# A change to a kernel

A Trainium2 kernel in raw Bass. Each change is traced through the code before it is run; then its result is given, and at the end why.

## The inputs

From the reference program:

~~~python
kernel_name = 'mk_xattn_seq_d4_seqx_r4_3291c4'
~~~

The reference program's inputs, by name, type and shape:

~~~text
x: float32 [16, 128, 256]
ctx_768: float32 [16, 128, 192]
mask_BxS2_if1: int32 [16, 128]
L0_xattn_ln1_g: float32 [256]
L0_xattn_ln1_b: float32 [256]
L0_xattn_a1_Wq: float32 [256, 1024]
L0_xattn_a1_Wk: float32 [256, 1024]
L0_xattn_a1_Wv: float32 [256, 1024]
L0_xattn_a1_Wo: float32 [1024, 256]
L0_xattn_a1_bo: float32 [256]
L0_xattn_ln2_g: float32 [256]
L0_xattn_ln2_b: float32 [256]
L0_xattn_a2_Wq: float32 [256, 1024]
L0_xattn_a2_Wk: float32 [192, 1024]
L0_xattn_a2_Wv: float32 [192, 1024]
L0_xattn_a2_Wo: float32 [1024, 256]
L0_xattn_a2_bo: float32 [256]
L0_xattn_ln3_g: float32 [256]
L0_xattn_ln3_b: float32 [256]
L0_xattn_ff_Wp: float32 [256, 2048]
L0_xattn_ff_bp: float32 [2048]
L0_xattn_ff_Wo: float32 [1024, 256]
L0_xattn_ff_bo: float32 [256]
L1_xattn_Wq: float32 [256, 2048]
L1_xattn_Wk: float32 [192, 2048]
L1_xattn_Wv: float32 [192, 2048]
L1_xattn_Wo: float32 [2048, 256]
L1_xattn_gamma: float32 [256]
L1_xattn_beta: float32 [256]
L2_xattn_Wq: float32 [256, 1024]
L2_xattn_Wk: float32 [192, 1024]
L2_xattn_Wv: float32 [192, 1024]
L2_xattn_Wo: float32 [1024, 256]
L2_xattn_bo: float32 [256]
L2_xattn_gamma: float32 [256]
L2_xattn_beta: float32 [256]
L3_xattn_Wq1: float32 [256, 1024]
L3_xattn_Wk1: float32 [256, 1024]
L3_xattn_Wv1: float32 [256, 1024]
L3_xattn_Wo1: float32 [1024, 256]
L3_xattn_bo1: float32 [256]
L3_xattn_Wq2: float32 [256, 1024]
L3_xattn_Wk2: float32 [192, 1024]
L3_xattn_Wv2: float32 [192, 1024]
L3_xattn_Wo2: float32 [1024, 256]
L3_xattn_bo2: float32 [256]
L3_xattn_Wp: float32 [256, 2048]
L3_xattn_bp: float32 [2048]
L3_xattn_W2: float32 [1024, 256]
L3_xattn_b2: float32 [256]
L3_xattn_g1: float32 [256]
L3_xattn_be1: float32 [256]
L3_xattn_g2: float32 [256]
L3_xattn_be2: float32 [256]
L3_xattn_g3: float32 [256]
L3_xattn_be3: float32 [256]
~~~

## The kernel

This version passes the check below. Parts that the changes do not touch are left out, as marked.

~~~python
from contextlib import ExitStack
import concourse.bass as bass
from concourse import mybir
ALU = mybir.AluOpType
ACT = mybir.ActivationFunctionType
F32 = mybir.dt.float32
F32R = mybir.dt.float32r
I32 = mybir.dt.int32
AX_X = mybir.AxisListType.X
P = 128
B = 16
D = 256
# ... lines 13 to 20 left out
GROUPS = B // 2
GT = 2 * P
# ... lines 23 to 26 left out
SELF, CROSS, FF, L1 = "self", "cross", "ff", "l1"
KIND = [SELF, CROSS, FF, L1, CROSS, SELF, CROSS, FF]
LAST = len(KIND) - 1
L1PH = KIND.index(L1)
# ... lines 31 to 46 left out
HIDDEN_BIAS = {2: "L0_xattn_ff_bp", 7: "L3_xattn_bp"}
Q_SCALE = [HD ** -0.5, HD ** -0.5, None, None, 1.0, HD ** -0.5, HD ** -0.5, None]
V_SCALE = [1.0, 1.0, None, None, HD ** -0.5, 1.0, 1.0, None]
UNITS = 4
# ... lines 51 to 59 stand in the diff
    return ph <= LAST and KIND[ph] in (SELF, CROSS)
LOOP = 2
def later(ph, g, left, n):
    return (ph, g + n) if left >= n else (ph + 1, n - left - 1)
def projected(ph, g, left):
    after = later(ph, g, left, 1)
    return after if attends(ph) and attends(after[0]) else None
def prepared(ph, g, left):
    if attends(ph):
        after = later(ph, g, left, 2)
        return after if attends(after[0]) or left == 1 else None
    if KIND[ph] == L1:
        return (ph, g + 2) if left >= 2 else None if left else (ph + 1, 0)
# ... lines 73 to 88 stand in the diff
    if KIND[ph] == L1:
# ... lines 90 to 99 stand in the diff
for _p in range(LAST + 1):
    G_BASE.append(_n + opening_uses(_p))
    _n = G_BASE[-1] + (GROUPS - 2) * body_uses(_p, LOOP) + body_uses(_p, 1) + body_uses(_p, 0)
G_BASE.append(_n)
assert all(n % 2 == 0 for n in G_BASE)
def uses_before(ph, g):
    if isinstance(g, int) and g == GROUPS - 1:
        return G_BASE[ph] + (GROUPS - 2) * body_uses(ph, LOOP) + body_uses(ph, 1)
    return G_BASE[ph] + g * body_uses(ph, LOOP)
def halves_before(ph, g):
    if isinstance(g, int):
        return uses_before(ph, g) // 2
    return G_BASE[ph] // 2 + g * (body_uses(ph, LOOP) // 2)
def quads_before(ph, g):
    return GROUPS * before(QUADS, ph) + g * QUADS[ph]
def quads_behind(ph, g):
    return quads_before(ph, g) + QUADS[ph]
def o_before(ph, g):
# ... lines 118 to 123 stand in the diff
    return 2 * norms_before(ph, 0 if KIND[ph] == L1 else g)
def build(nc, t, out):
    with ExitStack() as ctx:
        def sb(name, shape, dt=F32):
            return ctx.enter_context(nc.sbuf_tensor(name, shape, dt))
        def sem(name):
            return ctx.enter_context(nc.semaphore(name))
        X = sb("X", [P, B, D])
        XB = sb("XB", [P, 2, D])
        WAh, WAl = sb("WAh", [P, 6 * CH], F32R), sb("WAl", [P, 6 * CH], F32R)
        WBh, WBl = sb("WBh", [P, 2 * CH], F32R), sb("WBl", [P, 2 * CH], F32R)
        raw = sb("raw", [P, 8 * CH])
        big = sb("big", [P, 8 * CH])
        Oh, Ol = sb("Oh", [P, 2 * CH], F32R), sb("Ol", [P, 2 * CH], F32R)
        hTh, hTl = sb("hTh", [P, 2, GT], F32R), sb("hTl", [P, 2, GT], F32R)
        hTf = sb("hTf", [P, 2, GT])
        cRaw = sb("cRaw", [P, 2, 2 * P])
        cTh, cTl = sb("cTh", [P, 2, GT], F32R), sb("cTl", [P, 2, GT], F32R)
        Z = sb("Z", [P, 2, D])
        Pr = sb("Pr", [P, 4, 4 * P])
        PT = sb("PT", [P, 2, 4 * P])
        ident = sb("ident", [P, P])
        bo_rows = sb("bo_rows", [P, 9, D])
        norm_cols = sb("norm_cols", [P, len(NORMS), 2, 2])
# ... lines 148 to 159 left out
        GE, Uf = Pr[:, :, 0:GT], Pr[:, :, GT:2 * GT]
        TT = big[:, 8 * GT:20 * GT].rearrange("p (m n) -> p m n", m=12)
        cA = big[:, 20 * GT:21 * GT]
        cB = big[:, 21 * GT:23 * GT].rearrange("p (b e n) -> p b e n", b=2, e=2)
        cU = big[:, 0:2 * GT].rearrange("p (b n) -> p b n", b=2)
        R1, R2, R3 = sb("R1", [P, 2, D]), sb("R2", [P, 2, D]), sb("R3", [P, 2, D])
        mask_row = big[0:1, 24 * GT:24 * GT + B * P].bitcast(I32)
        mask_tile = WBh[:, 12 * P:12 * P + GT]
# ... lines 168 to 185 left out
        params_loaded = sem("params_loaded")
        first_loaded = [sem(f"first_loaded_{w}") for w in "qkvo"]
        raw_loaded = sem("raw_loaded")
        big_loaded = sem("big_loaded")
# ... lines 190 to 195 stand in the diff
        second_split = sem("second_split")
        cb_zeroed = sem("cb_zeroed")
        wa_rounded, wa_split = sem("wa_rounded"), sem("wa_split")
        wb_rounded, wb_split = sem("wb_rounded"), sem("wb_split")
        g_full = sem("g_full")
        m_full, merged = sem("m_full"), sem("merged")
        g_drained = [sem("g_drained0"), sem("g_drained1")]
# ... lines 203 to 206 left out
        cu_copied = sem("cu_copied")
# ... lines 208 to 232 left out
        def rows_of(ph):
            w = [t[n] for n in WEIGHTS[ph]]
            if KIND[ph] == FF:
# ... lines 236 to 238 left out
            if KIND[ph] == L1:
# ... lines 240 to 245 left out
            for n in (1, 2):
                to = raw[:, 2 * n * CH:(2 * n + 2) * CH].rearrange("p (c n) -> p c n", c=2)
                if KIND[ph] == SELF:
# ... lines 249 to 254 left out
        RAW_DMAS = [{SELF: 4, CROSS: 8, FF: 2, L1: 4}[k] for k in KIND]
# ... lines 256 to 261 left out
        def stacked(ph, c):
            return KIND[ph] == CROSS and c in (3, 5)
        PARAMS = 2
        def gh_due(ph, g, tiles):
            return GROUPS * 8 * sum(k == FF for k in KIND[:ph]) + 8 * g + tiles
        def o_parts(O, o):
            return O[:, :].rearrange("p (b n) -> p b n", b=2)[:, :, o * GT:(o + 1) * GT]
        def product_parts(W, n):
# ... lines 270 to 274 left out
                return [(to[:, :, h * P:(h + 1) * P], of[:, :, 0:P]),
                        (to[:, :, CH + h * DB:CH + (h + 1) * DB], of[:, :, P:DC])]
            at = 2 * NA + H1 * D + (h // 2) * D
            parts = [(W[:, 2 * NA + h * D:2 * NA + (h + 1) * D], ps[:, 0:D])]
# ... lines 279 to 284 stand in the diff
        def opens(g):
            return isinstance(g, int) and g == 0
        def opened(count):
            return not (isinstance(count, int) and count == 0)
        def groups(eng, body, ph, first=True):
            if first:
                body(ph, 0, LOOP)
            with eng.Fori(1, GROUPS - 2) as g:
                body(ph, g, LOOP)
            body(ph, GROUPS - 2, 1)
            body(ph, GROUPS - 1, 0)
        @block.sync
        def _(sp):
            def load_weights(ph):
                for to, src in rows_of(ph):
                    sp.dma_start(to, src).then_inc(raw_loaded, 16)
            def load_context(ph, g):
                n = context_preps_before(ph, g)
                src = t["ctx_768"][bass.ds(2 * g, 2), :, :].rearrange("b p n -> p b n")
                if ph == L1PH and not opens(g):
# ... lines 305 to 320 stand in the diff
                                 X[:, bass.ds(2 * g, 2), :]).then_inc(stored, 16)
            xs = t["x"].rearrange("b p n -> p b n")
            sp.dma_start(X[:, 0:2, :], xs[:, 0:2, :]).then_inc(x_loaded, 16)
            for n, ((to, src), loaded) in enumerate(zip(rows_of(0), first_loaded)):
                sp.dma_start(to, src).then_inc(loaded, 16)
                if n == 1:
                    sp.dma_start(X[:, 2:4, :], xs[:, 2:4, :]).then_inc(x_second_loaded, 16)
# ... lines 328 to 334 stand in the diff
                    if KIND[ph] != L1:
                        sp.wait_ge(wa_split, wa_due(ph, A_CHUNKS[ph]))
                        sp.wait_ge(wb_split, wb_due(ph, B_CHUNKS[ph]))
                    load_weights(ph + 1)
                if ph + 1 == L1PH:
                    sp.wait_ge(m_full, merges_before(ph, 0))
                    sp.dma_start(raw_v1[:, 0, :], t["L1_xattn_Wv"][0:P, :]).then_inc(big_loaded, 16)
                    sp.dma_start(raw_v1[0:DB, 1, :], t["L1_xattn_Wv"][P:DC, :]).then_inc(big_loaded, 16)
                    sp.dma_start(raw_v1[DB:P, 1, :], t["L1_xattn_Wv"][P:DC, :]).then_inc(big_loaded, 16)
                    sp.dma_start(raw_o1, t["L1_xattn_Wo"].rearrange("(c p) n -> p c n", p=P)).then_inc(big_loaded, 16)
                if ph == L1PH:
                    load_context(ph, 0)
                    sp.wait_ge(pre_turned, H1)
                    load_weights(ph + 1)
                    sp.wait_ge(pre_full, 2 * H1)
                    sp.dma_start(mask_row, t["mask_BxS2_if1"].rearrange("b n -> (b n)").unsqueeze(0)).then_inc(mask_loaded, 16)
                groups(sp, body, ph, not attends(ph))
            sp.wait_ge(stored, 16 * GROUPS)
        @block.gpsimd
        def _(pool):
# ... lines 355 to 368 left out
            def body(ph, g, left):
# ... lines 370 to 372 left out
                if KIND[ph] != L1:
                    if opened(merges_before(ph, g)):
                        pool.wait_ge(merged, merges_before(ph, g))
                    if ph == L1PH + 1:
                        pool.wait_ge(post_done, B if left == 0 else B - 2)
                    pool.tensor_tensor(XB[:, :, :], X[:, bass.ds(2 * g, 2), :],
                                       bo_rows[:, ph:ph + 1, :].to_broadcast([P, 2, D]), ALU.add).then_inc(xb_ready, 1)
                if KIND[ph] == FF:
                    for m in range(8):
                        pool.wait_ge(gh_done, gh_due(ph, g, m + 1))
                        pool.tensor_tensor(Ol[:, m * GT:(m + 1) * GT], Uf[:, m % 4, :],
                                           Oh[:, m * GT:(m + 1) * GT].bitcast(F32), ALU.subtract).then_inc(gl_done, 1)
# ... lines 385 to 396 left out
        def _(act):
# ... lines 398 to 407 left out
            def turn_x_batch(ph, b, use, k):
                act.wait_ge(g_full, use + 1)
                x_part(ph, b, psG[k])
            def x_part(ph, b, ps):
                if KIND[ph] == L1:
                    act.activation(hTh[:, :, b * P:(b + 1) * P], ps[:, 0:GT].rearrange("p (c n) -> p c n", c=2),
                                   ACT.Copy).then_inc(x_turned, 1)
                    return
                for c in range(2):
# ... lines 417 to 436 stand in the diff
                for h in range(4):
                    ins = act.activation(Pr[:, i % 4, h * P:(h + 1) * P], scores[:, h * P:(h + 1) * P], ACT.Exp,
                                         bias=negmax[:, i % 4, h:h + 1], accum_out=esum[:, i % 4, h:h + 1])
                ins.then_inc(exp_done, 1)
# ... lines 441 to 444 left out
            def drain_q(ph, u, use, k=0):
                act.wait_ge(g_full, use + 1)
                act.activation(Q[:, 2 * u:2 * u + 2, :], psG[k][:, :].rearrange("p (f n) -> p f n", f=2),
                               ACT.Copy, scale=Q_SCALE[ph]).then_inc(g_drained[k], 1)
# ... lines 449 to 451 left out
            def drain_k(u, use):
                act.wait_ge(g_full, use + 1)
                act.activation(K[:, 2 * u:2 * u + 2, :], psG[1][:, :].rearrange("p (f n) -> p f n", f=2),
                               ACT.Copy).then_inc(g_drained[1], 1)
            def drain_v(ph, half, use):
                act.wait_ge(g_full, use + 1)
                act.activation(V[:, 1, half * 512:(half + 1) * 512], psG[1][:, :], ACT.Copy,
                               scale=V_SCALE[ph]).then_inc(g_drained[1], 1)
            def project(ph, use):
                for u in range(4):
# ... lines 462 to 464 left out
                    if ph and u != 1:
                        act.wait_ge(g_full, G_BASE[ph] - opening_uses(ph))
# ... lines 467 to 469 left out
                if KIND[ph] == CROSS:
                    turn_second(ph)
                drain_k(3, use + 7)
                for i in range(3):
                    exps(ph, 0, i, psS[i])
# ... lines 475 to 481 stand in the diff
                    drain_v(ph, 1, use + 11)
            def attention(ph, g, left):
                ub, proj, nxt = uses_before(ph, g), projected(ph, g, left), prepared(ph, g, left)
                p0 = 12 if proj else 0
                for u in range(2):
                    if proj and opens(g):
# ... lines 488 to 495 left out
                    elif proj and left == 0:
# ... lines 497 to 504 left out
                    elif proj:
# ... lines 506 to 521 left out
                if left == 1:
                    act.wait_ge(raw_loaded, raw_due(ph + 1))
                    act.wait_ge(g_full, ub + 8)
# ... lines 525 to 532 left out
                if proj:
                    exps(*proj, 0, psS[0])
                    exps(*proj, 1, psS[1])
                    drain_v(proj[0], 1, ub + 11)
# ... lines 537 to 544 stand in the diff
                nxt, ub = prepared(ph, g, left), uses_before(ph, g)
                bias = hid_cols[:, list(HIDDEN_BIAS).index(ph), :]
                if opens(g):
                    act.wait_ge(params_loaded, 16 * PARAMS)
                def gate(m):
# ... lines 550 to 552 left out
                    act.activation(GE[:, m % 4, :], hidden_ps[m % 4][:, GT:2 * GT], ACT.Gelu,
                                   bias=bias[:, 8 + m:9 + m]).then_inc(gelu_done, 1)
                def round_hidden(m):
                    act.wait_ge(hidden_done, gh_due(ph, g, m + 1))
                    act.activation(Oh[:, m * GT:(m + 1) * GT], Uf[:, m % 4, :], ACT.Copy).then_inc(gh_done, 1)
                if opens(g):
# ... lines 559 to 570 left out
            def reassociated(ph, g, left):
                nxt, ub, qb = prepared(ph, g, left), uses_before(ph, g), quads_before(ph, g)
                at = l1_order(left).index
                def round_u(i):
# ... lines 575 to 578 left out
                    act.activation(U[:, CH + j * GT:CH + (j + 1) * GT], psO[1][:, 0:GT], ACT.Copy).then_inc(o_rounded, 1)
# ... lines 580 to 597 left out
                if left == 0:
                    for c in range(3):
                        round_chunk(ph + 1, c)
                    turn_x_batch(nxt[0], 0, ub + at("X0"), 1)
                if left:
# ... lines 603 to 611 stand in the diff
                if left:
# ... lines 613 to 619 stand in the diff
            def drain_t(u, use, k):
                act.wait_ge(g_full, use + 1)
                act.activation(TT[:, 2 * u:2 * u + 2, :], psG[k][:, :].rearrange("p (m n) -> p m n", m=2),
                               ACT.Copy, scale=D1 ** -0.5).then_inc(g_drained[k], 1)
# ... lines 624 to 628 left out
            bodies = {SELF: attention, CROSS: attention, FF: mlp, L1: reassociated}
# ... lines 630 to 635 left out
            for ph in range(len(KIND)):
                if KIND[ph] == L1:
# ... lines 638 to 643 left out
                                act.wait_ge(pre_full, n - 1)
                            act.activation(Pr[:, 2 * s, :], psS[s][:, :], ACT.Copy).then_inc(pre_q, 1)
                        if n >= 1:
                            round_product(n - 1)
# ... lines 648 to 654 stand in the diff
                    exps(ph, 0, 0, l1_ps[0])
                if attends(ph) and opening_uses(ph):
                    project(ph, G_BASE[ph] - context_uses(ph) - 12)
                groups(act, bodies[KIND[ph]], ph)
        @block.vector
        def _(dve):
            def moments_part(step, done, st, m, y, a, c, e, n):
# ... lines 662 to 666 left out
                elif n == 1:
# ... lines 668 to 671 left out
                elif n == 2:
                    dve.wait_ge(step, done + 6)
                    dve.tensor_tensor(e, c[:, 0, :], c[:, 1, :], ALU.add).then_inc(step, 1)
                elif n == 3:
                    dve.wait_ge(step, done + 7)
                    dve.tensor_scalar(a[:, 0, :].bitcast(I32), e.bitcast(I32), 1, None, ALU.logical_shift_right).then_inc(step, 1)
                elif n == 4:
                    dve.wait_ge(step, done + 8)
                    dve.tensor_scalar(y[:, 0, :].bitcast(I32), a[:, 0, :].bitcast(I32), -1.0, MAGIC, ALU.mult, ALU.add).then_inc(step, 1)
                else:
# ... lines 682 to 685 left out
                    elif at == 1:
# ... lines 687 to 690 left out
            def norm_part(ph, g, n):
                done = LN_STEPS * norms_before(ph, g)
                if KIND[ph] == L1:
                    if n == 0:
                        for b in range(2):
                            dve.tensor_copy(Z[:, b:b + 1, :], X[:, bass.ds(2 * g + b, 1), :]).then_inc(z_ready, 1)
                elif n == 0:
                    for b in range(2):
                        dve.bn_stats(stats[:, b, :], X[:, bass.ds(2 * g + b, 1), :].rearrange("p b n -> p (b n)")).then_inc(ln_step, 1)
                elif n < NORM_PARTS - 1:
                    moments_part(ln_step, done + 2, stats, means[:, :], rstd, sa, sc, ve[:, :], n - 1)
                else:
                    dve.wait_ge(ln_step, done + LN_STEPS)
                    for b in range(2):
                        dve.tensor_scalar(Z[:, b:b + 1, :], X[:, bass.ds(2 * g + b, 1), :], means[:, b:b + 1], rstd[:, 3, b:b + 1],
# ... lines 706 to 709 left out
            def turn_x_batch(ph, g, b, use, k):
                dve.wait_ge(g_full, use + 1)
                x_low(ph, g, b, psG[k]).then_inc(g_drained[k], 1)
# ... lines 713 to 715 left out
            def x_low(ph, g, b, ps):
                r, done = 2 * (GROUPS * ph + g), 4 * norms_before(ph, g)
                cols = slice(b * P, (b + 1) * P)
                dve.wait_ge(x_turned, r + b + 1)
                if KIND[ph] == L1:
                    return dve.tensor_tensor(hTl[:, :, cols], ps[:, 0:GT].rearrange("p (c n) -> p c n", c=2),
# ... lines 722 to 728 left out
            def turn_c_batch(ph, g, b, use, k):
                ps, cols = psG[k], slice(b * P, (b + 1) * P)
                dve.wait_ge(g_full, use + 1)
                dve.wait_ge(c_turned, 2 * context_preps_before(ph, g) + b + 1)
                if KIND[ph] == L1:
                    dve.tensor_copy(cB[0:DB, b, 0, :], ps[0:DB, P:2 * P])
                    dve.tensor_copy(cB[DB:P, b, 1, :], ps[DB:P, P:2 * P]).then_inc(g_drained[k], 1)
                else:
                    dve.tensor_tensor(cTl[:, :, cols], ps[:, 0:GT].rearrange("p (c n) -> p c n", c=2),
                                      cTh[:, :, cols].bitcast(F32), ALU.subtract).then_inc(g_drained[k], 1)
            def turn_x(ph, g, first):
                for b in range(2):
                    turn_x_batch(ph, g, b, first[0] + b, (first[1] + b) % 2)
            def turn_c(ph, g, first):
                for b in range(2):
                    turn_c_batch(ph, g, b, first[0] + b, (first[1] + b) % 2)
            def copy_context(g):
                if not opens(g):
                    dve.wait_ge(pv_done, quads_before(L1PH, g))
                dve.tensor_copy(cU[:, :, 0:DC], cRaw[:, :, 0:DC]).then_inc(cu_copied, 1)
            def maxima(ph, g, i, scores):
                dve.reduce_max(negmax[:, i % 4, :], scores, AX_X, negate=True).then_inc(max_ready, 1)
            def score_maxima(ph, g, i):
                dve.wait_ge(s_full, quads_before(ph, g) + i + 1)
                ps = l1_ps[i % 3] if KIND[ph] == L1 else psS[i % 4]
# ... lines 754 to 764 left out
            def residual(ph, g, b, sums=psO):
                dve.wait_ge(m_full, merges_before(ph, g) + b + 1)
                dve.wait_ge(xb_ready, norms_before(ph, g) + 1)
                dve.tensor_tensor(X[:, bass.ds(2 * g + b, 1), :], sums[b][:, 0:D].unsqueeze(1), XB[:, b:b + 1, :],
                                  ALU.add).then_inc(merged, 1)
            def own_writes(ph, g):
                if opened(merges_before(ph, g)):
                    dve.wait_ge(merged, merges_before(ph, g))
                if ph == L1PH + 1:
                    dve.wait_ge(post_done, B - 2 if opens(g) else B)
            def drain_k(u, use, k=1):
                dve.wait_ge(g_full, use + 1)
                dve.tensor_copy(K[:, 2 * u:2 * u + 2, :], psG[k][:, :].rearrange("p (f n) -> p f n", f=2)).then_inc(g_drained[k], 1)
            def drain_q(ph, u, use):
                dve.wait_ge(g_full, use + 1)
                dve.tensor_scalar(Q[:, 2 * u:2 * u + 2, :], psG[0][:, :].rearrange("p (f n) -> p f n", f=2), Q_SCALE[ph], None,
                                  ALU.mult).then_inc(g_drained[0], 1)
            def drain_v(ph, half, use, b=0):
                dve.wait_ge(g_full, use + 1)
                dve.tensor_scalar(V[:, b, half * 512:(half + 1) * 512], psG[b][:, :], V_SCALE[ph], None,
                                  ALU.mult).then_inc(g_drained[b], 1)
            def project(ph, use):
# ... lines 787 to 808 left out
                if KIND[ph] == CROSS:
                    turn_second(ph, 0)
                    drain_v(ph, 0, use + 9, 1)
                    reciprocals(ph, 0, 1)
                    turn_second(ph, 1)
# ... lines 814 to 820 stand in the diff
                    drain_v(ph, 1, use + 10)
                    reciprocals(ph, 0, 2)
                    reciprocals(ph, 0, 3)
                    turn_second(ph, 0)
                    turn_second(ph, 1)
            def attention(ph, g, left):
                ub, proj, nxt = uses_before(ph, g), projected(ph, g, left), prepared(ph, g, left)
                p0 = 12 if proj else 0
# ... lines 829 to 841 left out
                if ph == L1PH + 1 and opens(g):
                    for n in range(POST_PARTS):
                        post_part(GROUPS - 1, n)
# ... lines 845 to 849 left out
                if proj:
# ... lines 851 to 862 left out
                    if opens(g):
# ... lines 864 to 868 left out
                    if opens(g):
# ... lines 870 to 890 left out
                for use, k in zip(order, ring_places(order)):
# ... lines 892 to 894 left out
                    else:
                        turn = turn_x_batch if use[0] == "X" else turn_c_batch
                        turn(*nxt, b, ub + p0 + k, k % 2)
                    if use in ("X0", "X1") and proj:
                        for i in range(2):
                            reciprocals(*proj, 2 * b + i)
                    if use == "M0" and left == 1:
                        dve.wait_ge(wa_split, wa_due(ph + 1, 2))
                        low_chunk(ph + 1, 2)
                    if use == "M1" and left == 1:
                        low_chunk(ph + 1, 3)
            def mlp(ph, g, left):
                nxt, ub = prepared(ph, g, left), uses_before(ph, g)
                bias = hid_cols[:, list(HIDDEN_BIAS).index(ph), :]
                if opens(g):
                    dve.wait_ge(params_loaded, 16 * PARAMS)
                own_writes(ph, g)
                if opens(g):
                    low_b(ph, 0)
                    low_b(ph, 1)
                for m in range(8):
# ... lines 916 to 918 left out
                    dve.scalar_tensor_tensor(Uf[:, m % 4, :], hidden_ps[m % 4][:, 0:GT], bias[:, m:m + 1], GE[:, m % 4, :],
# ... lines 920 to 927 left out
            def reassociated(ph, g, left):
                nxt, ub, qb = prepared(ph, g, left), uses_before(ph, g), quads_before(ph, g)
                at = l1_order(left).index
                own_writes(ph, g)
                def low_u(i):
# ... lines 933 to 936 left out
                    cols = slice(CH + j * GT, CH + (j + 1) * GT)
                    dve.wait_ge(o_rounded, o_before(ph, g) + i + 1)
                    dve.tensor_tensor(lo[:, cols], psO[1][:, 0:GT], hi[:, cols].bitcast(F32),
                                      ALU.subtract).then_inc(o_drained, 1)
                def add_stream(b):
                    use = at(f"M{b}")
                    k = use % 2
                    if not opens(g):
                        dve.wait_ge(post_done, 2 * g)
                    dve.wait_ge(g_full, ub + use + 1)
                    dve.tensor_tensor(R1[:, b:b + 1, :], psG[k][:, 0:D].unsqueeze(1), X[:, bass.ds(2 * g + b, 1), :],
                                      ALU.add).then_inc(g_drained[k], 1)
                    dve.wait_ge(g_drained[k], halves_before(ph, g) + use // 2 + 1)
# ... lines 950 to 954 left out
                def last_norm(start, end):
                    for n in range(start, end):
                        if not opens(g):
# ... lines 958 to 985 left out
                if left:
                    low_u(3)
                    turn_c_batch(ph, g + 1, 0, ub + at("C0"), 1)
                else:
                    turn_x_batch(*nxt, 0, ub + at("X0"), 1)
                    low_u(3)
                    turn_x_batch(*nxt, 1, ub + at("X1"), 0)
                    low_chunk(ph + 1, 2)
                add_stream(1)
                if left:
# ... lines 996 to 1003 stand in the diff
            def post_part(g, n):
                done = POST_STEPS * g + 2
                if n < 14:
                    moments_part(post_step, done, pstats, pmeans[:, :], prstd, psa, psc, pve[:, :], n)
# ... lines 1008 to 1011 left out
                for b in range(2):
# ... lines 1013 to 1015 left out
                    elif n == 15:
                        dve.wait_ge(post_step, done + 1 + b)
                        dve.tensor_tensor(R3[:, b, :], R2[:, b, :], bo_rows[:, L1PH, :], ALU.mult).then_inc(post_step, 1)
                    else:
                        dve.wait_ge(post_step, done + 3 + b)
                        dve.tensor_tensor(X[:, bass.ds(2 * g + b, 1), :], R3[:, b:b + 1, :], bo_rows[:, 8:9, :],
                                          ALU.add).then_inc(post_done, 1)
            def write_mask(g):
                dve.tensor_scalar(mask_added, mask_row[:, bass.ds(g * GT, GT)], 0, NEG, ALU.is_equal,
# ... lines 1025 to 1043 left out
            bodies = {SELF: attention, CROSS: attention, FF: mlp, L1: reassociated}
# ... lines 1045 to 1052 left out
            for ph in range(len(KIND)):
                if KIND[ph] == L1:
# ... lines 1055 to 1073 left out
                    turn_c(ph, 0, (G_BASE[ph] - 8, 0))
# ... lines 1075 to 1078 left out
                    turn_x(ph, 1, (G_BASE[ph] - 2, 0))
                    score_maxima(ph, 0, 0)
                if attends(ph) and opening_uses(ph):
                    project(ph, G_BASE[ph] - context_uses(ph) - 12)
# ... lines 1083 to 1086 left out
        def _(pe):
# ... lines 1088 to 1091 left out
            def bank_free(ph, g, k):
                pe.wait_ge(g_drained[k % 2], halves_before(ph, g) + k // 2)
            def turn_x_batch(ph, g, b, k, free):
                free(k)
                pe.wait_ge(z_ready, 2 * (GROUPS * ph + g) + b + 1)
                for c in range(2):
                    ins = pe.transpose(psG[k % 2][:, c * P:(c + 1) * P], Z[:, b, c * P:(c + 1) * P], ident[:, :])
                ins.then_inc(g_full, 1)
            def turn_c_batch(ph, g, b, k, free):
                if b == 0:
                    pe.wait_ge(context_loaded, 32 * (context_preps_before(ph, g) + 1))
                free(k)
                for c in range(2):
                    ins = pe.transpose(psG[k % 2][:, c * P:(c + 1) * P], cRaw[:, b, c * P:(c + 1) * P], ident[:, :])
                ins.then_inc(g_full, 1)
            def turn_second(ph):
                for b in range(2):
                    pe.wait_ge(z_ready, 2 * (GROUPS * ph + 1) + b + 1)
# ... lines 1110 to 1112 left out
            def turn_x(ph, g, first, free):
                for b in range(2):
                    turn_x_batch(ph, g, b, first + b, free)
            def turn_c(ph, g, first, free):
                for b in range(2):
                    turn_c_batch(ph, g, b, first + b, free)
            def turn_probabilities(ph, g, i):
                qb = quads_before(ph, g)
                ps = psS[0 if KIND[ph] == L1 else i % 4]
                pe.wait_ge(p_ready, qb + i + 1)
                if KIND[ph] == L1 and i >= 1:
# ... lines 1124 to 1127 left out
            def project(ph, u, k, free, keys):
                context = KIND[ph] == CROSS and keys
                c0 = 2 * keys
                pe.wait_ge(wa_split, wa_due(ph, c0 + 2))
                free(k)
                for f in (2 * u, 2 * u + 1):
                    ps = psG[k % 2][:, (f % 2) * GT:(f % 2 + 1) * GT]
                    for c in range(2):
                        cols = slice((c0 + c) * CH + f * P, (c0 + c) * CH + (f + 1) * P)
                        if context and c == 1:
                            pe.matmul(ps, WAh[:, cols], cTh[:, 1, :], start=False, stop=False)
                            ins = pe.matmul(ps, WAh[:, cols], cTl[:, 1, :], start=False, stop=True)
                        else:
                            h, l = (cTh, cTl) if context else (hTh, hTl)
                            ins = three(ps, WAh[:, cols], WAl[:, cols], h[:, c, :], l[:, c, :], c == 0, c == 1)
                ins.then_inc(g_full, 1)
            def values(ph, b, half, k, free):
                cross = KIND[ph] == CROSS
                ps, tok = psG[k % 2][:, :], slice(b * P, (b + 1) * P)
                pe.wait_ge(wa_split, wa_due(ph, 6))
                free(k)
                h, l = (cTh, cTl) if cross else (hTh, hTl)
# ... lines 1150 to 1156 left out
                ins.then_inc(g_full, 1)
            def scores(ph, g, s):
                if ph or s or not opens(g):
# ... lines 1160 to 1171 left out
            def attention(ph, g, left):
                proj, nxt = projected(ph, g, left), prepared(ph, g, left)
                hb, qb, ob = halves_before(ph, g), quads_before(ph, g), o_before(ph, g)
                p0 = 12 if proj else 0
# ... lines 1176 to 1181 stand in the diff
                        values(proj[0], k % 2, (k - 8) // 2, k, free)
                def weigh(j):
                    pe.wait_ge(pt_ready, qb + 2 * j + 2)
                    if j < 2:
                        pe.wait_ge(g_drained[j], hb)
                        pe.wait_ge(g_drained[1 - j], hb)
# ... lines 1188 to 1238 left out
                turn_probabilities(ph, g, 0)
                turn_probabilities(ph, g, 1)
                if ph == 0 and opens(g):
                    turn_probabilities(ph, g, 2)
# ... lines 1243 to 1249 stand in the diff
                piece(1)
                if not (ph == 0 and opens(g)):
                    turn_probabilities(ph, g, 3)
                piece(2)
# ... lines 1254 to 1268 left out
                for use, k in zip(order, ring_places(order)):
                    if use[0] == "M":
                        merge(int(use[1]))
                    else:
                        turn = turn_x_batch if use[0] == "X" else turn_c_batch
                        turn(*nxt, int(use[1]), p0 + k, free)
            def mlp(ph, g, left):
                nxt, hb = prepared(ph, g, left), halves_before(ph, g)
                def free(k):
                    bank_free(ph, g, k)
                for k in (0, 1):
                    pe.wait_ge(g_drained[k], hb)
                pe.wait_ge(wa_split, wa_due(ph, 4))
                for m in range(8):
                    if m >= 4:
                        pe.wait_ge(hidden_done, gh_due(ph, g, m - 3))
                    for part in range(2):
                        for c in range(2):
                            at = (2 * c + part) * CH + m * P
                            ins = three(hidden_ps[m % 4][:, part * GT:(part + 1) * GT], WAh[:, at:at + P], WAl[:, at:at + P],
# ... lines 1289 to 1291 left out
                if nxt:
                    turn_x(*nxt, 0, free)
                pe.wait_ge(wb_split, wb_due(ph, B_CHUNKS[ph]))
                for b in range(2):
                    for m in range(8):
                        if b == 0:
                            pe.wait_ge(gl_done, gh_due(ph, g, m + 1))
                        o, w = slice(m * GT + b * P, m * GT + (b + 1) * P), slice(m * D, (m + 1) * D)
                        ins = three(psO[b][:, 0:D], Oh[:, o], Ol[:, o], WBh[:, w], WBl[:, w], m == 0, m == 7)
                    ins.then_inc(m_full, 1)
            def context_scores(g, i):
# ... lines 1303 to 1307 left out
                if i == 3:
                    pe.wait_ge(exp_done, quads_before(L1PH, g) + 1)
# ... lines 1310 to 1312 left out
                for p in range(2):
                    pe.matmul(ps[:, p * GT:(p + 1) * GT], TT[:, H1 + 2 * j + p, tok],
# ... lines 1315 to 1320 left out
            def reassociated(ph, g, left):
                nxt, hb = prepared(ph, g, left), halves_before(ph, g)
                qb, ob = quads_before(ph, g), o_before(ph, g)
                at = l1_order(left).index
                def free(k):
                    bank_free(ph, g, k)
                def weigh(i):
                    b = i // 2
                    pe.wait_ge(pt_ready, qb + i + 1)
                    if i == 0:
                        pe.wait_ge(cu_copied, g + 1)
# ... lines 1332 to 1335 left out
                    for e in range(2):
                        ins = pe.matmul(psO[1][e * DB:(e + 1) * DB, 0:GT], cU[:, b, P:DC], pairs[:, :, e, :],
                                        start=True, stop=True)
                    ins.then_inc(pv_done, 1)
                def merge(b):
                    k = at(f"M{b}")
                    free(k)
# ... lines 1343 to 1346 left out
                    ins.then_inc(g_full, 1)
                def next_tiles(u):
                    if left:
                        stream_by_a(u, at(f"T{u}"), free)
                if left:
                    pe.wait_ge(g_drained[1], hb - 1)
                else:
                    for k in (0, 1):
                        pe.wait_ge(g_drained[k], hb)
# ... lines 1356 to 1358 left out
                if left:
                    pe.wait_ge(g_drained[1], hb)
# ... lines 1361 to 1370 left out
                if left == 0:
                    turn_x_batch(*nxt, 0, at("X0"), free)
                next_tiles(3)
                weigh(3)
                if left:
                    turn_c_batch(ph, g + 1, 0, at("C0"), free)
                else:
                    turn_x_batch(*nxt, 1, at("X1"), free)
                next_tiles(4)
# ... lines 1380 to 1387 stand in the diff
                if left >= 2:
                    turn_x(*nxt, at("X0"), free)
            def stream_by_a(u, k, free):
                free(k)
                for m in (2 * u, 2 * u + 1):
                    for c in range(2):
                        at = c * NA + m * P
                        ins = three(psG[k % 2][:, (m % 2) * GT:(m % 2 + 1) * GT], WAh[:, at:at + P], WAl[:, at:at + P],
                                    hTh[:, c, :], hTl[:, c, :], c == 0, c == 1)
                ins.then_inc(g_full, 1)
            def products_of_weights():
                def turn(n):
                    h, s = n % H1, n % 2
                    if 2 <= n < H1:
                        pe.wait_ge(pre_q, n - 1)
                    if n >= 2:
                        pe.wait_ge(pre_k, n - 1)
                    if n == H1:
                        pe.wait_ge(big_loaded, 64)
                    for d in range(2):
                        at = h * D1 + d * P
                        if n < H1:
                            for c in range(2):
                                pe.transpose(psS[s][:, d * D + c * P:d * D + (c + 1) * P], raw_q1[:, c, at:at + P], ident[:, :])
                        w = raw_k1 if n < H1 else raw_v1
                        for c in range(2):
                            ins = pe.transpose(psO[s][:, (2 * d + c) * P:(2 * d + c + 1) * P], w[:, c, at:at + P], ident[:, :])
                    ins.then_inc(pre_turned, 1)
# ... lines 1416 to 1438 left out
                pe.wait_ge(raw_loaded, raw_due(L1PH))
                turn(0)
                for n in range(2 * H1):
                    if n + 1 < 2 * H1:
                        turn(n + 1)
                    product(n)
            bodies = {SELF: attention, CROSS: attention, FF: mlp, L1: reassociated}
            pe.wait_ge(ident_ready, 2)
            turn_x(0, 0, 0, lambda k: None)
            for ph in range(len(KIND)):
                if KIND[ph] == L1:
                    first = (G_BASE[ph] - opening_uses(ph)) // 2
                    for k in (0, 1):
                        pe.wait_ge(g_drained[k], first)
                    pe.wait_ge(merged, merges_before(ph, 0))
                    products_of_weights()
                    def free(k):
                        pe.wait_ge(g_drained[k % 2], first + k // 2)
                    for u in range(2):
                        pe.wait_ge(pre_lo, 2 * H1 - 1 + u)
                        stream_by_a(u, u, free)
                    turn_c(ph, 0, 2, free)
                    for u in range(2, 6):
                        stream_by_a(u, 2 + u, free)
                    turn_x(ph, 1, 8, free)
# ... lines 1464 to 1466 left out
                if attends(ph) and opening_uses(ph):
                    first = (G_BASE[ph] - context_uses(ph) - 12) // 2
                    def free(k):
                        pe.wait_ge(g_drained[k % 2], first + k // 2)
# ... lines 1471 to 1476 stand in the diff
                    scores(ph, 0, 0)
                    if KIND[ph] == CROSS:
                        turn_second(ph)
# ... lines 1480 to 1488 stand in the diff
    import numpy as np
    import concourse.bacc as bacc
    from concourse.bass_utils import run_bass_kernel_spmd
    laid_out = {name: inputs[name] for name in ["x", "ctx_768", "mask_BxS2_if1"] + [n for ws in WEIGHTS for n in ws]}
# ... lines 1493 to 1497 left out
    rows = BIASES[:L1PH] + ["L1_xattn_gamma"] + BIASES[L1PH + 1:] + ["L1_xattn_beta"]
# ... lines 1499 to 1501 left out
    for name, a in laid_out.items():
        arrays[f"in_{name}"] = a = np.ascontiguousarray(a)
        tensors[name] = nc.dram_tensor(f"in_{name}", a.shape, mybir.dt.from_np(a.dtype), kind="ExternalInput").ap()
    out = nc.dram_tensor("out_x", (B, P, D), F32, kind="ExternalOutput").ap()
# ... lines 1506 to 1508 left out
~~~

## The check

Each version is built for the chip and then run in the instruction-level simulator with its race detector on. The run must end, and the outputs must be finite and agree with the reference within bounds. A version can fail by a data race, a semaphore race, a deadlock, NaN or inf, wrong values, a read of memory that it has not written, or a refusal by the build. The simulator fills memory that was never written with NaN and refuses most reads of bytes that still belong to an earlier tile.

## Change 1, to the kernel above

~~~diff
--- before.py
+++ after.py
@@ -51,9 +51,13 @@
 PAIR = 2
 QUADS = [{SELF: 8, CROSS: 8, FF: 0, L1: 4}[k] for k in KIND]
 O_USES = [{SELF: 4, CROSS: 4, FF: 0, L1: 4}[k] for k in KIND]
-PREP_USES = {SELF: 2, CROSS: 4, FF: 2, L1: 2}
+PREP_USES = [4 if k == CROSS and CROSS not in KIND[:n] else 2 for n, k in enumerate(KIND)]
 A_CHUNKS = [{SELF: 6, CROSS: 6, FF: 4, L1: 0}[k] for k in KIND]
 B_CHUNKS = [{SELF: 2, CROSS: 2, FF: 2, L1: 0}[k] for k in KIND]
+def turned(ph):
+    return KIND[ph] == CROSS and CROSS not in KIND[:ph]
+def reloaded(ph):
+    return KIND[ph] == CROSS and not turned(ph)
 def before(counts, ph):
     return sum(counts[:ph])
 def attends(ph):
@@ -73,16 +77,16 @@
     after = later(ph, g, left, 1)
     return None if after[0] == LAST + 1 else after
 def prep_uses(group):
-    return PREP_USES[KIND[group[0]]] if group else 0
+    return PREP_USES[group[0]] if group else 0
 def l1_order(left):
     if left == 0:
-        return ["M0", "X0", "X1", "M1", "C0", "C1"]
+        return ["M0", "X0", "X1", "M1"]
     order = ["T0", "T1", "T2", "M0", "T3", "C0", "T4", "M1", "C1", "T5"]
     return order + ["X0", "X1"] if left >= 2 else order
 def tail_order(nxt):
     if not nxt:
         return ["M0", "M1"]
-    return ["X0", "M0", "X1", "C0", "M1", "C1"] if KIND[nxt[0]] == CROSS else ["X0", "M0", "X1", "M1"]
+    return ["X0", "M0", "X1", "C0", "M1", "C1"] if turned(nxt[0]) else ["X0", "M0", "X1", "M1"]
 def ring_places(order):
     return [sum(u[0] != "M" for u in order[:n]) for n in range(len(order))]
 def body_uses(ph, left):
@@ -90,10 +94,10 @@
         return len(l1_order(left))
     return 12 * bool(projected(ph, 0, left)) + prep_uses(prepared(ph, 0, left))
 def context_uses(ph):
-    return 2 * (KIND[ph] == CROSS)
+    return 2 * turned(ph)
 def opening_uses(ph):
     if attends(ph) and not (ph and attends(ph - 1)):
-        return 12 + context_uses(ph) + (PREP_USES[KIND[ph]] if ph == 0 else 0)
+        return 12 + context_uses(ph) + (PREP_USES[ph] if ph == 0 else 0)
     return 10 if KIND[ph] == L1 else 0
 G_BASE = []
 _n = 0
@@ -118,6 +122,8 @@
     return GROUPS * before(O_USES, ph) + g * O_USES[ph]
 def context_preps_before(ph, g):
     return GROUPS * sum(k in (CROSS, L1) for k in KIND[:ph]) + g
+def reloads_before(ph, g):
+    return GROUPS * sum(reloaded(p) for p in range(ph)) + g
 def norms_before(ph, g):
     return GROUPS * sum(k != L1 for k in KIND[:ph]) + g
 def merges_before(ph, g):
@@ -190,6 +196,7 @@
         context_loaded = sem("context_loaded")
         mask_loaded = sem("mask_loaded")
         stored = sem("stored")
+        context_kept, context_back = sem("context_kept"), sem("context_back")
         ident_ready = sem("ident_ready")
         sign_ready = sem("sign_ready")
         second_full = sem("second_full")
@@ -279,6 +286,8 @@
             return parts + [(W[:, at:at + D], ps[:, D:2 * D])] if e else parts
         def key_tile(n):
             return Pr[:, 2 * (n % 2) + 1, :] if n < H1 else Pr[:, n % 4, :]
+        kept_hi = nc.dram_tensor("kept_hi", (GROUPS, P, 2, GT), F32, kind="Internal").ap()
+        kept_lo = nc.dram_tensor("kept_lo", (GROUPS, P, 2, GT), F32, kind="Internal").ap()
         block = ctx.enter_context(nc.Block())
         def chunk(c):
             return slice(c * CH, (c + 1) * CH)
@@ -305,16 +314,27 @@
                     sp.wait_ge(cu_copied, g)
                 elif ph > 1 or not opens(g):
                     sp.wait_ge(c_turned, 2 * n)
-                if ph == L1PH + 1 and opens(g):
-                    sp.wait_ge(cu_copied, GROUPS)
                 sp.dma_start(cRaw[:, :, 0:DC], src).then_inc(context_loaded, 16)
                 sp.dma_start(cRaw[:, :, DC:2 * P], src[:, :, P:DC]).then_inc(context_loaded, 16)
+            def keep_context(g):
+                sp.dma_start(kept_hi[bass.ds(g, 1), :, :, :].rearrange("g p c n -> p (g c) n"), cTh[:, :, :].bitcast(F32)).then_inc(context_kept, 16)
+                sp.dma_start(kept_lo[bass.ds(g, 1), :, :, :].rearrange("g p c n -> p (g c) n"), cTl[:, :, :].bitcast(F32)).then_inc(context_kept, 16)
+            def fetch_context(g):
+                sp.wait_ge(context_kept, 32 * GROUPS)
+                sp.dma_start(cTh[:, :, :].bitcast(F32), kept_hi[bass.ds(g, 1), :, :, :].rearrange("g p c n -> p (g c) n")).then_inc(context_back, 16)
+                sp.dma_start(cTl[:, :, :].bitcast(F32), kept_lo[bass.ds(g, 1), :, :, :].rearrange("g p c n -> p (g c) n")).then_inc(context_back, 16)
             def body(ph, g, left):
                 nxt = prepared(ph, g, left)
                 if KIND[ph] == L1 and left:
                     load_context(ph, g + 1)
-                elif nxt and KIND[nxt[0]] == CROSS:
+                elif nxt and turned(nxt[0]):
                     load_context(*nxt)
+                    for k in (0, 1):
+                        sp.wait_ge(g_drained[k], halves_before(ph, g) + body_uses(ph, left) // 2)
+                    keep_context(nxt[1])
+                elif nxt and reloaded(nxt[0]):
+                    sp.wait_ge(g_full, uses_before(ph, g) + 12 * bool(projected(ph, g, left)))
+                    fetch_context(nxt[1])
                 if ph == LAST:
                     sp.wait_ge(merged, merges_before(ph, g) + 2)
                     sp.dma_start(out[bass.ds(2 * g, 2), :, :].rearrange("b p n -> p b n"),
@@ -328,7 +348,8 @@
             sp.dma_start(X[:, 4:B, :], xs[:, 4:B, :]).then_inc(x_rest_loaded, 16)
             for ph in range(len(KIND)):
                 if attends(ph) and ph and not attends(ph - 1):
-                    load_context(ph, 1)
+                    sp.wait_ge(g_full, G_BASE[ph])
+                    fetch_context(1)
                 if attends(ph):
                     body(ph, 0, LOOP)
                 if ph < LAST and ph + 1 != L1PH + 1:
@@ -417,20 +438,22 @@
                     ins = act.activation(hTh[:, c, b * P:(b + 1) * P], ps[:, c * P:(c + 1) * P], ACT.Identity,
                                          scale=norm_cols[:, ph, 0, c:c + 1], bias=norm_cols[:, ph, 1, c:c + 1])
                 ins.then_inc(x_turned, 1)
-            def turn_c_batch(ph, b, use, k):
+            def turn_c_batch(ph, g, b, use, k):
                 ps = psG[k]
                 act.wait_ge(g_full, use + 1)
                 if KIND[ph] == L1:
                     act.activation(cA[:, b * P:(b + 1) * P], ps[:, 0:P], ACT.Copy).then_inc(c_turned, 1)
                 else:
+                    if not opens(g):
+                        act.wait_ge(context_kept, 32 * g)
                     act.activation(cTh[:, :, b * P:(b + 1) * P], ps[:, 0:GT].rearrange("p (c n) -> p c n", c=2),
                                    ACT.Copy).then_inc(c_turned, 1)
             def turn_x(ph, g, first):
                 for b in range(2):
                     turn_x_batch(ph, b, first[0] + b, (first[1] + b) % 2)
-            def turn_c(ph, first):
+            def turn_c(ph, g, first):
                 for b in range(2):
-                    turn_c_batch(ph, b, first[0] + b, (first[1] + b) % 2)
+                    turn_c_batch(ph, g, b, first[0] + b, (first[1] + b) % 2)
             def exps(ph, g, i, scores):
                 qb = quads_before(ph, g)
                 act.wait_ge(max_ready, qb + i + 1)
@@ -475,7 +498,6 @@
                 if KIND[ph] == CROSS:
                     drain_v(ph, 1, use + 11)
                     exps(ph, 0, 3, psS[3])
-                    turn_c(ph, (use + 12, 0))
                 else:
                     exps(ph, 0, 3, psS[3])
                     turn_second(ph)
@@ -537,8 +559,10 @@
                 order = tail_order(nxt)
                 for use, k in zip(order, ring_places(order)):
                     if use[0] in "XC":
-                        turn = turn_x_batch if use[0] == "X" else turn_c_batch
-                        turn(nxt[0], int(use[1]), ub + p0 + k, k % 2)
+                        if use[0] == "X":
+                            turn_x_batch(nxt[0], int(use[1]), ub + p0 + k, k % 2)
+                        else:
+                            turn_c_batch(*nxt, int(use[1]), ub + p0 + k, k % 2)
                     if use in ("X0", "X1") and proj:
                         exps(*proj, 2 + int(use[1]), psS[2 + int(use[1])])
             def mlp(ph, g, left):
@@ -603,9 +627,9 @@
                     drain_t(3, ub + at("T3"), 0)
                 round_u(3)
                 if left:
-                    turn_c_batch(ph, 0, ub + at("C0"), 1)
+                    turn_c_batch(ph, g + 1, 0, ub + at("C0"), 1)
                     drain_t(4, ub + at("T4"), 0)
-                    turn_c_batch(ph, 1, ub + at("C1"), 0)
+                    turn_c_batch(ph, g + 1, 1, ub + at("C1"), 0)
                     drain_t(5, ub + at("T5"), 1)
                 if left >= 2:
                     turn_x(*nxt, (ub + at("X0"), 0))
@@ -613,7 +637,6 @@
                     exps(ph, g + 1, 0, l1_ps[0])
                 if left == 0:
                     turn_x_batch(nxt[0], 1, ub + at("X1"), 0)
-                    turn_c(nxt[0], (ub + at("C0"), 0))
             def drain_turned(ph, g, i):
                 act.wait_ge(t_full, quads_before(ph, g) + i + 1)
                 act.activation(PT[:, i % 2, :], psS[0][:, :], ACT.Copy).then_inc(pt_ready, 1)
@@ -648,7 +671,7 @@
                     round_product(2 * H1 - 1)
                     for u in range(2):
                         drain_t(u, G_BASE[ph] - 10 + u, u)
-                    turn_c(ph, (G_BASE[ph] - 8, 0))
+                    turn_c(ph, 0, (G_BASE[ph] - 8, 0))
                     for u in range(2, 6):
                         drain_t(u, G_BASE[ph] - 8 + u, u % 2)
                     turn_x(ph, 1, (G_BASE[ph] - 2, 0))
@@ -814,7 +837,6 @@
                     drain_v(ph, 1, use + 10)
                     reciprocals(ph, 0, 2)
                     reciprocals(ph, 0, 3)
-                    turn_c(ph, 1, (use + 12, 0))
                 else:
                     drain_v(ph, 0, use + 9, 1)
                     reciprocals(ph, 0, 1)
@@ -996,8 +1018,6 @@
                     turn_c_batch(ph, g + 1, 1, ub + at("C1"), 0)
                     copy_context(g + 1)
                     score_maxima(ph, g + 1, 0)
-                else:
-                    turn_c(*nxt, (ub + at("C0"), 0))
                 if left >= 2:
                     turn_x(*nxt, (ub + at("X0"), 0))
             POST_PARTS = 17
@@ -1176,6 +1196,8 @@
                 def free(k):
                     bank_free(ph, g, k)
                 def piece(k):
+                    if k == 1 and reloaded(proj[0]):
+                        pe.wait_ge(context_back, 32 * (reloads_before(*proj) + 1))
                     if proj and k < 8:
                         project(proj[0], k // 2, k, free, k % 2 == 1)
                     elif proj:
@@ -1243,7 +1265,7 @@
                     turn_probabilities(ph, g, 3)
                 if opens(g) and opening_uses(ph):
                     pe.wait_ge(second_split, 2 * (ph > 0) + 2)
-                pe.wait_ge(g_drained[1], hb - (KIND[proj[0]] == CROSS))
+                pe.wait_ge(g_drained[1], hb - turned(proj[0]))
                 piece(0)
                 if not (ph == 0 and opens(g)):
                     turn_probabilities(ph, g, 2)
@@ -1380,8 +1402,6 @@
                 merge(1)
                 if left:
                     turn_c_batch(ph, g + 1, 1, at("C1"), free)
-                else:
-                    turn_c(*nxt, at("C0"), free)
                 if left:
                     context_scores(g + 1, 0)
                 next_tiles(5)
@@ -1471,6 +1491,8 @@
                     if ph == 0:
                         free(1)
                     for k in range(7):
+                        if k == 4 and reloaded(ph):
+                            pe.wait_ge(context_back, 32 * (reloads_before(ph, 0) + 1))
                         project(ph, k % 4, k, free, k >= 4)
                     for k in range(2):
                         pe.wait_ge(g_drained[k], first + 3)
@@ -1480,9 +1502,7 @@
                     project(ph, 3, 7, free, True)
                     for k in range(8, 12):
                         values(ph, k % 2, (k - 8) // 2, k, free)
-                    if KIND[ph] == CROSS:
-                        turn_c(ph, 1, 12, free)
-                    else:
+                    if KIND[ph] != CROSS:
                         turn_second(ph)
                 groups(pe, bodies[KIND[ph]], ph)
 def kernel(**inputs):
~~~

### Trace

1. The hunks in order.
 - `PREP_USES` becomes a list by phase. `turned` and `reloaded` are new. `prep_uses`, `l1_order(0)`, `tail_order`, `context_uses` and `opening_uses` shrink, which shifts the counts of `g_full` and `g_drained`.
 - `reloads_before` is new, as are the semaphores `context_kept` and `context_back`.
 - Two DRAM tensors, `kept_hi` and `kept_lo`, each (8, 128, 2, 256) F32.
 - SP: the `cu_copied` wait goes, `keep_context` and `fetch_context` are added, and both `body` and the phase opening change.
 - ACT: `turn_c_batch` takes `g` and waits on `context_kept`. The context turns of the phase 4 opening and of the last L1 body go.
 - DVE: the same turns go.
 - PE: `piece` and the opening wait on `context_back`, `hb - turned(...)` replaces the CROSS test, and the turns go.

2. Phase table. `KIND` is SELF, CROSS, FF, L1, CROSS, SELF, CROSS, FF. `turned` holds for 1 only and `reloaded` for 4 and 6. `PREP_USES` is 2,4,2,2,2,2,2,2. `opening_uses` is 14 for phase 0, 10 for phase 3 and 12 for phase 4. Body sizes are 12+2, 12+4, 4 or 10, all even, so the `G_BASE` assertion holds.

3. Are the removed ring uses gone on all three engines? In the phase 4 opening, PE drops `turn_c(ph, 1, 12, free)`, ACT drops `turn_c(ph, (use + 12, 0))` and DVE drops `turn_c(ph, 1, (use + 12, 0))`. `G_BASE[4] - 0 - 12` is the base in each. In the last L1 body all three drop C0 and C1. The order left is M0 bank 0, X0 bank 1, X1 bank 0, M1 bank 1, and the fixed banks in `turn_x_batch(*nxt, 0, ..., 1)` and `(…, 1, …, 0)` match. The counts agree.

4. Did the dropped C turns carry a wait that the opening of phase 4 needs? PE's old `free(5)` covered X0. Project 0 reads both halves of `hTh` and `hTl`. Now `merge(1)` does `free(3)`, a wait for `g_drained[1] >= hb+1`, which is X0's drain. The opening's `free(0)` waits for `g_drained[0] >= first`, with first = hb+2, which covers M0 and X1. DVE's `x_low` waited on `x_turned`, so ACT's high part is covered as well. Both halves are ordered.

5. Which groups are kept? `prepared(0,6,1)` = (1,0), `prepared(0,7,0)` = (1,1), and (1,g) with left 2 gives (1,g+2) for g = 0..5. That is groups 0 to 7, once each, in order. `prepared(1,6,1)` = (2,0) takes no branch, and (1,7) gives None. `context_kept` ends at 8*32 = 256.

6. Does the keep read finished tiles? SP waits for both `g_drained[k] >= halves_before + body_uses//2`, which is +8 of 16 uses. C0 is use 14 on bank 0 and C1 is use 15 on bank 1. Their drains are DVE's `cTl` writes, each behind `c_turned`, which ACT raises on its `cTh` write. Both tensors are complete.

7. Can the next turn overwrite a tile still being stored? For group g, ACT waits `context_kept >= 32*g`, the total of groups 0..g-1. Group 1 waits 32, group 4 waits 128, group 7 waits 224. Keep g is issued only after group g's drains, which follow that wait, so no later DMA can fill the count. The Trainium skill (DMA page) warns about two DMAs in flight sharing one semaphore. Here each wait asks for the full total of everything issued, so the partial fill does not arise. DVE's write follows through `c_turned`.

8. Does SP lock up? In body (0,6) SP loads context 0, waits for the drains, and keeps. Body (0,7) then loads context 1, where `c_turned >= 2` is met. In body (1,0), SP waits for that body's drains before `load_weights(2)`. The printed ACT wait on `raw_loaded` for the next phase is under `left == 1`, so body (1,0) does not need phase 2's weights. No cycle.

9. Fetch order. L1's last body has `nxt` = (4,0). `projected` is None there, so SP waits `g_full >= uses_before(3,7)` and fetches 0. At phase 4 SP waits `g_full >= G_BASE[4]` and fetches 1. Body (4,0) fetches 2 and body (4,5) fetches 7. Bodies (5,6), (5,7) and (6,0) fetch (6,0), (6,1) and (6,2), up to (6,7). That is 16 pairs, agreeing with `reloads_before` g and 8+g.

10. WAR on `cTh`/`cTl`: fetch (4,1) waits for all 12 opening uses, keys and values included. In body (4,g) the wait is `uses_before + 12`, after the projection of g+1 has read its tile, and then g+2 is fetched. In (5,7) the projection is (6,0), covered by +12. The first fetch also waits `context_kept >= 256`, so every store has landed in DRAM; that closes the DRAM read-after-write too. Every matmul on the old tile lies in phase 1.

11. RAW: PE waits `context_back >= 32` before opening project 4, the first key use (`k >= 4`). In bodies, `piece(1)` is the first key piece and waits 32*(r+1), where (4,1) needs 64 and (6,0) needs 288. The next pair is issued only after `g_full` passes the projections behind that wait, so no foreign increment meets it. Deadlock? Fetch (4,0) depends on nothing from the opening, and `load_weights(4)` was issued in phase 3 beforehand. It closes.

12. `hb - turned(proj[0])`: for proj (4,·) and (6,·) the last bank 1 use of the body before is now X1, so hb is required and given. For proj (1,·) C1 is last, hb-1 covers X1, and `free(1)` covers C1 before the keys. At body (4,0) the bank 1 drain of V at use 11 is done by ACT before its body. It is met.

13. `reloaded(proj[0])` in `piece` would raise if `piece(1)` ran with proj None. The printed `pe.wait_ge(g_drained[1], hb - ...proj[0]...)` at the same level before `piece(0)` shows this path always has a projection. Calls in the left-out lines 1188-1238 cannot be seen.

14. L1 contexts: `context_preps_before(3,0)` = 8, so `c_turned >= 16` and `context_loaded >= 288`, with nine loads issued. No `cRaw` load follows L1, so the removed `cu_copied` wait guards nothing.

15. Operands: both DMA sides are 4-byte F32 through bitcast, so SP performs no cast, which the skill's DMA page allows only from GpSimd. Sides are [128, 2, 256], with partitions in dim 0. The stored bits are already rounded, so the matmul inputs are unchanged. The merge `(g c)` has g of size 1. Whether the builder accepts it, and accepts a float32r operand filled through a float32 view, is something the Trainium skill does not say. The context turn uses no phase-dependent scale, so phases 4 and 6 can share phase 1's tiles.

16. Weighing: no race, stale read or cycle appears in the printed lines. The riskiest new access is the fetch into the single `cTh`/`cTl`. It is closed by `sp.wait_ge(g_full, uses_before(ph, g) + 12 * ...)` on one side and `pe.wait_ge(context_back, 32 * (reloads_before(*proj) + 1))` on the other. What remains is builder refusal and left-out lines. The forecast is a pass.

Verdict before the run: it passes the check (chance of passing: 77 in 100).

### Result

The version passed the check. It also gave the right result on a Trainium2 chip.

## Why change 1 passed

A near version read memory that it had not written, or went out of bounds:

~~~text
RuntimeError: Attempt to read data for sbuf tensor cBack (id: 20) accessed memory that's potentially conflicting with
  - cTh (line 134, 
~~~

From that version to this one:

~~~diff
--- before.py
+++ after.py
@@ -145,6 +145,4 @@
         hTf = sb("hTf", [P, 2, GT])
         cRaw = sb("cRaw", [P, 2, 2 * P])
-        with nc.sbuf_tensor("cBack", [P, 4, GT], F32) as cBack:
-            pass
         cTh, cTl = sb("cTh", [P, 2, GT], F32R), sb("cTl", [P, 2, GT], F32R)
         Z = sb("Z", [P, 2, D])
@@ -320,10 +318,10 @@
                 sp.dma_start(cRaw[:, :, DC:2 * P], src[:, :, P:DC]).then_inc(context_loaded, 16)
             def keep_context(g):
-                sp.dma_start(kept_hi[bass.ds(g, 1), :, :, :].rearrange("g p c n -> p (g c) n"), cBack[:, 0:2, :]).then_inc(context_kept, 16)
-                sp.dma_start(kept_lo[bass.ds(g, 1), :, :, :].rearrange("g p c n -> p (g c) n"), cBack[:, 2:4, :]).then_inc(context_kept, 16)
+                sp.dma_start(kept_hi[bass.ds(g, 1), :, :, :].rearrange("g p c n -> p (g c) n"), cTh[:, :, :].bitcast(F32)).then_inc(context_kept, 16)
+                sp.dma_start(kept_lo[bass.ds(g, 1), :, :, :].rearrange("g p c n -> p (g c) n"), cTl[:, :, :].bitcast(F32)).then_inc(context_kept, 16)
             def fetch_context(g):
                 sp.wait_ge(context_kept, 32 * GROUPS)
-                sp.dma_start(cBack[:, 0:2, :], kept_hi[bass.ds(g, 1), :, :, :].rearrange("g p c n -> p (g c) n")).then_inc(context_back, 16)
-                sp.dma_start(cBack[:, 2:4, :], kept_lo[bass.ds(g, 1), :, :, :].rearrange("g p c n -> p (g c) n")).then_inc(context_back, 16)
+                sp.dma_start(cTh[:, :, :].bitcast(F32), kept_hi[bass.ds(g, 1), :, :, :].rearrange("g p c n -> p (g c) n")).then_inc(context_back, 16)
+                sp.dma_start(cTl[:, :, :].bitcast(F32), kept_lo[bass.ds(g, 1), :, :, :].rearrange("g p c n -> p (g c) n")).then_inc(context_back, 16)
             def body(ph, g, left):
                 nxt = prepared(ph, g, left)
~~~

Since the result is a pass, the weak point is the single pair `cTh`/`cTl`, now both stored to and refilled from DRAM.

- **Store.** SP waits for both `g_drained[k]` at `halves_before(ph, g) + body_uses(ph, left) // 2`, which covers C0 and C1 (uses 14 and 15 of 16). ACT's `act.wait_ge(context_kept, 32 * g)` holds back the next overwrite.
- **Refill.** SP waits for `context_kept` at 256, and for `g_full` past the 12 projection uses, where there is a projection (the first fetch, in the last L1 body, has none). PE waits for `context_back` at `32 * (reloads_before(*proj) + 1)` before its first key piece. Each such wait asks for the total of all DMAs issued so far, so it meets the Trainium skill's rule in "DMA: Bandwidth & Descriptors" that only the full count means landed.

The near version opened `cBack` in a `with` block that closed before `cTh` and `cTl` were allocated. It then read `cBack` in its DMAs. The message names `cBack` against `cTh`; the read is likely the first `kept_hi` store. The deciding rule comes from the message and the check: most reads of bytes that still belong to another tensor, here `cTh`, are refused. Here the DMAs name `cTh[:, :, :].bitcast(F32)` and `cTl[:, :, :].bitcast(F32)`, the tensors that ACT and DVE write. Both layouts total 4 KiB per partition, so the same bytes were likely meant; the near version on a chip is not run.

The trace in hindsight. The forecast was right. Steps 6, 7, 10 and 11 decided it: finished tile before the store, store before overwrite, last read before refill, refill before the key matmul.

Step 2 is false in "Body sizes are 12+2, 12+4, 4 or 10". An L1 body with `left` 2 has 12 uses, an FF body with a successor has 2, and bodies (1,7), (6,7) and (7,7) have 0. All are even, so its conclusion about the assertion stands.

Step 13 rested partly on left-out lines for other calls of `piece`. Step 15 left open the `(g c)` merge and float32r operands filled through a float32 view; the result settles both for this kernel's DMAs from the Internal DRAM tensors `kept_hi` and `kept_lo`, on the chip too.

To carry over. When a change stores a live SBUF tile to DRAM and refills it later, check the last write before the store, the store before the next overwrite, the last read before the refill, and the full DMA count before the first use. Check also that each DMA names a tensor whose allocation is still open.
